# A change to a kernel

A Trainium2 kernel in raw Bass. Each change is traced through the code before it is run; then its result is given, and at the end why.

## The inputs

The reference program's inputs, by name, type and shape:

~~~text
L0_attn_hidden_states: float32 [16, 512, 256]
L0_attn_qkv_w: float32 [768, 256]
L0_attn_q_norm_w: float32 [256]
L0_attn_k_norm_w: float32 [256]
L0_attn_lr_proj_w: float32 [12, 256]
L0_attn_lr_proj_b: float32 [12]
L0_attn_w0: float32 [4, 128, 64]
L0_attn_w1: float32 [4, 64, 128]
L0_attn_w2: float32 [4, 128, 64]
L0_ffn_centroids: float32 [16, 256]
L0_ffn_expert_biases: float32 [16]
L0_ffn_Wr: float32 [16, 256, 256]
L0_ffn_br: float32 [16, 256]
L0_ffn_Ws: float32 [2, 256, 256]
L0_ffn_bs: float32 [2, 256]
L1_attn_gamma: float32 [256]
L1_attn_w_qkv: float32 [256, 3072]
L1_attn_w_out: float32 [1024, 256]
L1_ffn_weight: float32 [256, 256]
L1_ffn_alpha: float32 [1]
L1_ffn_bias: float32 [256]
~~~

## The kernel

This version passes the check below. Parts that the changes do not touch are left out, as marked.

~~~python
from contextlib import ExitStack
import concourse.bass as bass
from concourse import mybir
F32 = mybir.dt.float32
F32R = mybir.dt.float32r
ALU = mybir.AluOpType
ACT = mybir.ActivationFunctionType
AX = mybir.AxisListType
P = 128
D = 256
KD = D // P
NE = 16
NS = 2
FH, FD, FM = 4, 64, 128
H, DH = 16, 64
S = 512
TB = S // P
HP = H // 2
# ... lines 19 to 21 left out
class Step:
    def __init__(self, reg, scale, const):
        self.reg, self.scale, self.const = reg, scale, const
    def __add__(self, d):
        return Step(self.reg, self.scale, self.const + d)
    def slot(self, ring):
        assert self.reg is None or self.scale % ring == 0
        return self.const % ring
    def within(self, lo, hi):
        return True if self.reg is not None else lo <= self.const < hi
# ... lines 32 to 34 left out
def after(eng, sem, per, step, k):
    value = step.times(per, k)
    if step.reg is not None:
        assert step.scale * per + per * step.const + k > 0
        eng.wait_ge(sem, value)
    elif value > 0:
        eng.wait_ge(sem, value)
class Early:
    def __init__(self, nc, ctx):
# ... lines 44 to 47 left out
        self.wout = [w[:, n:n + m].rearrange("p (q n) -> p q n", q=HP) for w in self.halves]
        self.xT = [ctx.enter_context(nc.sbuf_tensor(f"xT_{p}", [P, KD, S], F32R)) for p in ("hi", "lo")]
        self.outs = ctx.enter_context(nc.sbuf_tensor("outs", [P, 2, S], F32))
        self.gamma1 = ctx.enter_context(nc.sbuf_tensor("gamma1", [P, KD], F32))
        self.xt_in, self.gamma_in, self.xh_act, self.xl_dve = [
            ctx.enter_context(nc.semaphore(n)) for n in ("xt_in", "gamma_in", "xh_act", "xl_dve")]
class Kept:
    def __init__(self, nc, ctx, tiles, jobs):
        def sb(name, shape, dt=F32):
            return ctx.enter_context(nc.sbuf_tensor(name, shape, dt))
# ... lines 58 to 66 left out
class Ahead:
    RING = 6
    def __init__(self, nc, ctx, io, part):
        self.acc = ctx.enter_context(nc.sbuf_tensor("acc_s", [P, self.RING, U, D], F32))
        self.x = ctx.enter_context(nc.sbuf_tensor("x_s", [P, self.RING, U, D], F32))
        self.a_in = [ctx.enter_context(nc.semaphore(f"a_in{i}_s")) for i in range(self.RING)]
# ... lines 73 to 98 left out
def need(eng, sem, per, n, k):
    if per * n + k > 0 and n >= 0:
        eng.wait_ge(sem, per * n + k)
def route(nc, io, rows, part, region, jobs, kept, ahead, wr, raw, bias_bc):
# ... lines 103 to 105 left out
    XR, XN, XT, RW = 3, 5, 8, 2
    spare = rows.shape[0] - NE * region
    with ExitStack() as ctx:
        def sb(name, shape, dt=F32):
            return ctx.enter_context(nc.sbuf_tensor(f"{name}_a", shape, dt))
        def sem(name):
            return ctx.enter_context(nc.semaphore(f"{name}_a"))
        def bank(name, n=1):
            return ctx.enter_context(nc.psum_tensor(f"{name}_a", [P, n, 512], F32))
# ... lines 115 to 128 left out
        before = sb("before", [P, P], F32R)
# ... lines 130 to 151 left out
        qn, acc = ahead.x[:, 0:2], ahead.x[:, 2:4]
# ... lines 153 to 173 left out
        small_in = [sem(f"small_in{i}") for i in range(7)]
        raw_in = [sem(f"raw_in{i}") for i in range(RW)]
        x_in = [sem(f"x_in{i}") for i in range(XR)]
        stored = [sem(f"stored{i}") for i in range(2)]
        sent = [sem(f"sent{i}") for i in range(XN)]
        (const_in, const_pool, const_dve, w1_act, wr_act, wr_dve, tern_dve, tern_pe, ln_dve, ln_pool, ln_act, t_pe,
         t_act, r_pe, r_act, r_dve, z_pool, zs_dve, zq_dve, q_pe, q_act, g_pe, g_act, g_dve, b_pe, b_act,
         rt_dve, rt_act, c_pe, tb_dve, ends_in) = map(sem, (
# ... lines 182 to 197 left out
        def _(sp):
# ... lines 199 to 221 left out
            for v in steps:
# ... lines 223 to 238 left out
                if 0 <= u < NU:
                    need(sp, b_act, 1, u, 1)
                    sp.dma_start(part[u], acc[:, u % 2]).then_inc(stored[u % 2], 16)
# ... lines 242 to 255 left out
        def _(g):
# ... lines 257 to 289 left out
            for v in steps:
                f2 = v + 2
                if 0 <= f2 < NU:
                    need(g, zs_dve, 1, f2, 1)
                    need(g, zq_dve, 3, f2 - 4, 1)
                    g.tensor_tensor(sums[:, f2 % 4, :, FH:FH + 1], sums[:, f2 % 4, :, FH:FH + 1], eps[:, 4:4 + U].unsqueeze(2),
                                    ALU.add).then_inc(z_pool, 1)
# ... lines 297 to 299 left out
                if v % 2 == 1 and 0 <= (v + 5) // 2 < GN:
# ... lines 301 to 303 left out
                    g.tensor_tensor(rstd[:, a % 2, 0], mv[:, a % 2, :, 1], eps[:, 0:TB], ALU.add).then_inc(ln_pool, 1)
# ... lines 305 to 308 left out
        def _(a):
# ... lines 310 to 317 left out
            for v in steps:
# ... lines 319 to 330 left out
                if 0 <= u < NU:
# ... lines 332 to 336 left out
                    a.activation(acc[:, u % 2].rearrange("p a b -> p (a b)"), psB[:, 0], ACT.Identity,
# ... lines 338 to 371 left out
        def _(v_):
# ... lines 373 to 378 left out
            def rest_of_weights():
                v.wait_ge(small_in[IN_S], 32)
                chain(v.tensor_tensor(wshare[:], raw_s[:, :, 0], raw_s[:, :, 1], ALU.add))
                chain(v.tensor_scalar(wshare[:], wshare[:], 1.0 / NS, None, ALU.mult))
                for k in range(KD):
                    chain(v.tensor_tensor(wshare[:, k, k * P:(k + 1) * P], wshare[:, k, k * P:(k + 1) * P], kept.ident[:], ALU.add))
                v.wait_ge(small_in[IN_B], 16 * NS * KD)
                chain(v.tensor_tensor(mean_b[:], raw_b[:, :, 0], raw_b[:, :, 1], ALU.add))
                chain(v.tensor_scalar(mean_b[:], mean_b[:], 1.0 / NS, None, ALU.mult))
            def ternary_delta():
                v.wait_ge(small_in[IN_T], 16)
                chain(v.tensor_reduce(delta[:, 0:1], raw_t[:].rearrange("p k n -> p (k n)"), AX.X, ALU.add, apply_absolute_value=True))
# ... lines 391 to 397 left out
            def hidden_product(u, p):
                c = 2 * u + p
                need(v, g_act, 1, c, 1)
                v.scalar_tensor_tensor(out=th[:, c % 8], in0=th[:, c % 8], scalar=1.0, in1=psG[:, :, 0:U * P],
                                       op0=ALU.add, op1=ALU.mult).then_inc(g_dve, 1)
# ... lines 403 to 414 left out
            def choose(q):
                s, r = small[:, q % 2], q % 2
                here = slice(q * TB, (q + 1) * TB)
                need(v, rt_act, 1, q, 1)
                route_op(q, 3, v.tensor_reduce(s[:, 1], expo[:, r], AX.X, ALU.add))
                route_op(q, 4, v.reciprocal(kept.share[0][:, here], s[:, 1]))
# ... lines 421 to 426 left out
            def choose_second(q):
                s, r = small[:, q % 2], q % 2
                here = slice(q * TB, (q + 1) * TB)
                route_op(q, 9, v.scalar_tensor_tensor(out=prob[:, r], in0=one[:, r, 0], scalar=-2.0, in1=prob[:, r],
                                                      op0=ALU.mult, op1=ALU.add))
# ... lines 432 to 436 left out
                route_op(q, 15, v.tensor_tensor(mask[:, r], one[:, r, 0], one[:, r, 1], ALU.add))
            def settle_places(q):
                r, here = q % 2, slice(q * TB, (q + 1) * TB)
                need(v, c_pe, 2, q, 1)
                route_op(q, 16, v.tensor_tensor(spot[:, r], psC[:, 0, 0:TB * NE].rearrange("p (t e) -> p t e", t=TB),
                                                in_tiles(ebase[:], TB), ALU.add))
                route_op(q, 17, v.tensor_tensor(one[:, r], one[:, r], spot[:, r].unsqueeze(1).to_broadcast([P, TOP, TB, NE]), ALU.mult))
                route_op(q, 18, v.tensor_reduce(kept.place_f[:, :, here], one[:, r], AX.X, ALU.add))
# ... lines 445 to 450 left out
            def make_tables():
                need(v, c_pe, 2, GN - 1, 2)
                tables(v.tensor_tensor(ends_u[:], psC[:, 0, 0:NE], ebase[:], ALU.add))
                tables(v.tensor_scalar(counts_i[:, 0:NE], psC[:, 0, 0:NE], float(P - 1), None, ALU.add))
                tables(v.tensor_scalar(counts_i[:, NE:2 * NE], counts_i[:, 0:NE], P.bit_length() - 1, None, ALU.arith_shift_right))
                tables(v.tensor_copy(tiles_f[:, 0], counts_i[:, NE:2 * NE]))
                tables(v.tensor_scalar(kept.step[:], tiles_f[:, 0], float(P), -float(region), ALU.mult, ALU.add))
                tables(v.tensor_tensor_scan(tiles_f[:, 1], masks[:, 2, 0:NE], tiles_f[:, 0], 0.0, ALU.mult, ALU.add))
# ... lines 459 to 462 left out
                v.tensor_reduce(jobs_f[:, 0], upto[:, 0], AX.X, ALU.add).then_inc(tb_dve, 1)
# ... lines 464 to 467 left out
                tables(v.tensor_reduce(jobs_f[:, 1], upto[:, 1], AX.X, ALU.add))
                tables(v.scalar_tensor_tensor(out=jobs_f[:, 2], in0=jobs_f[:, 0], scalar=float(region), in1=jcol[:, 2:4],
                                              op0=ALU.mult, op1=ALU.add))
                v.scalar_tensor_tensor(out=jobs_u[:, 1], in0=jobs_f[:, 1], scalar=-float(P), in1=jobs_f[:, 2],
                                       op0=ALU.mult, op1=ALU.add).then_inc(tb_dve, 1)
            def weights_low(c):
                if 0 <= c < 16:
                    at = weights_of_experts(c)
                    v.wait_ge(wr_act, c + 1)
# ... lines 477 to 483 stand in the diff
                    hidden_product(s, 0)
                if 0 <= f1 < NU:
                    need(v, z_pool, 2, f1, 2)
                    root = roots[:, f1 % 4]
                    v.scalar_tensor_tensor(out=qs[:, f1 % 4, 0], in0=root[:, :, FH:FH + 1].to_broadcast([P, U, FH]),
                                           scalar=1e-5, in1=root[:, :, 0:FH], op0=ALU.mult, op1=ALU.add).then_inc(zq_dve, 1)
                    need(v, zq_dve, 3, f1, 1)
                    v.reciprocal(qs[:, f1 % 4, 1], qs[:, f1 % 4, 0]).then_inc(zq_dve, 1)
                    need(v, zq_dve, 3, f1, 2)
                    need(v, q_pe, 1, f1 - 2, 1)
                    v.tensor_tensor(qn[:, f1 % 2].rearrange("p t (h d) -> p (t h) d", h=FH),
# ... lines 495 to 500 stand in the diff
                        v.wait_ge(const_in, 16 * 3)
                    at = f3 % GU * U
                    v.tensor_tensor(qw[:, f3 % 3], psR[:, :, 0:D], in_tiles(qw_bc[:], U), ALU.mult).then_inc(r_dve, 1)
                    v.tensor_tensor(score[:, f3 // GU % 2, at:at + U], psR[:, :, D:D + NE], in_tiles(ebias_bc[:], U),
                                    ALU.add).then_inc(r_dve, 1)
                if s % 2 == 1 and 0 <= (s + 5) // 2 < GN:
                    g = (s + 5) // 2
                    need(v, ln_pool, 2, g, 2)
                    v.scalar_tensor_tensor(out=rstd[:, g % 2, 2], in0=mv[:, g % 2, :, 0], scalar=-1.0, in1=rstd[:, g % 2, 1],
# ... lines 510 to 516 left out
                if 0 <= f3 < NU:
                    need(v, r_act, 3, f3, 3)
                    v.tensor_reduce(sums[:, f3 % 4, :, 0:FH], z2[:, f3 % 2].rearrange("p t (h d) -> p t h d", h=FH), AX.X,
                                    ALU.add).then_inc(zs_dve, 1)
# ... lines 521 to 548 left out
        def _(pe):
            pe.wait_ge(const_pool, POOL_CONST)
            def hidden(u, p):
# ... lines 552 to 557 left out
                for w, at in ((w0, 0), (w2, U * P)):
                    for j in range(2):
                        rows_j = slice(j * FD, (j + 1) * FD)
                        mm = pe.matmul(psG[:, j, at:at + U * P], w[rows_j, p],
                                       qt[rows_j, u % 2, p].rearrange("p a b -> p (a b)"), start=True, stop=True)
                mm.then_inc(g_pe, 1)
            for v in steps:
# ... lines 565 to 567 left out
                if 0 <= f4 < NU:
# ... lines 569 to 572 left out
                    for t in range(U):
                        for k in range(KD):
                            mm = pe.transpose(psT[:, 0, (t * KD + k) * P:(t * KD + k + 1) * P],
                                              xn[:, g % XN, at + t, k * P:(k + 1) * P], kept.ident[:])
                    mm.then_inc(t_pe, 1)
                if 0 <= f3 < NU:
# ... lines 579 to 583 left out
                    for t in range(U):
                        for k in range(KD):
                            mm = pe.matmul(psR[:, t, 0:D + NE], xt[:, f3 % XT, t, k], wq[:, k], start=(k == 0), stop=(k == KD - 1))
                    mm.then_inc(r_pe, 1)
                if v % 2 == 0 and 0 <= v // 2 < GN:
# ... lines 589 to 592 left out
                    for d in range(1, TB):
                        mm = pe.matmul(psC[:, 0, d * NE:TB * NE], every[:], picked[:, 0:(TB - d) * NE], start=False,
                                       stop=(d == TB - 1), skip_group_check=True)
                    mm.then_inc(c_pe, 1)
                if 0 <= v < NU:
                    hidden(v, 1)
                if 0 <= f1 < NU:
                    need(pe, zq_dve, 3, f1, 3)
                    need(pe, q_act, 1, f1 - 1, 1)
                    for p in range(FH // 2):
                        for t in range(U):
                            at = (p * U + t) * P
                            mm = pe.transpose(psQ[:, 0, at:at + P], qn[:, f1 % 2, t, p * P:(p + 1) * P], kept.ident[:])
                    mm.then_inc(q_pe, 1)
                if v % 2 == 0 and 0 <= v // 2 < GN:
# ... lines 608 to 611 left out
                    for d in range(1, TB):
                        mm = pe.matmul(psC[:, 0, 0:(TB - d) * NE], every[:], picked[:, d * NE:TB * NE], start=False,
                                       stop=(d == TB - 1), skip_group_check=True)
                    mm.then_inc(c_pe, 1)
                u = v - 1
                if 0 <= u < NU:
# ... lines 618 to 624 left out
                    rows_m = slice(m * P, (m + 1) * P)
# ... lines 626 to 629 left out
                    for j in range(2):
                        mm = pe.matmul(psB[j * FD:(j + 1) * FD, 0], w1[:, 2 * m + j], th[:, first:first + 3:2, j], start=False, stop=True,
                                       skip_group_check=True)
                    mm.then_inc(b_pe, 1)
# ... lines 634 to 636 left out
def experts(nc, io, rows, results, region, jobs, kept, ahead, second, wr, bias_bc):
    with ExitStack() as ctx:
        def sb(name, shape, dt=F32):
            return ctx.enter_context(nc.sbuf_tensor(f"{name}_e", shape, dt))
        def sem(name):
            return ctx.enter_context(nc.semaphore(f"{name}_e"))
        def bank(name, n=1):
            return ctx.enter_context(nc.psum_tensor(f"{name}_e", [P, n, 512], F32))
        XS = 12
# ... lines 646 to 651 left out
        psY = bank("psY", 3)
        x_in = [sem(f"x_in{i}") for i in range(XS)]
        y_out = [sem(f"y_out{i}") for i in range(4)]
        place_pool, t_pe, t_act, t_dve, y_pe, y_dve = map(sem, (
# ... lines 656 to 700 left out
        def _(g):
            g.tensor_copy(moved[:], kept.place_f[:]).then_inc(place_pool, 1)
            for e in range(1, NE):
# ... lines 704 to 706 left out
                g.tensor_tensor(moved[:], moved[:], shift[:], ALU.add).then_inc(place_pool, 1)
# ... lines 708 to 716 left out
        def _(v):
            weights = Offsets(mybir.EngineType.DVE, 0, (NE - 1) * D)
            for n in range(PAIRS + 1):
# ... lines 720 to 723 left out
                if m >= 0:
# ... lines 725 to 729 left out
                    for t in range(U):
                        v.tensor_tensor(ys[:, m % 4, t], psY[:, m % 3, t * D:(t + 1) * D], bias_bc[:, bass.ds(at[t], D)],
                                        ALU.add).then_inc(y_dve, 1)
        @block.tensor
        def _(pe):
            def turn(n):
                if n < PAIRS:
# ... lines 737 to 740 left out
                    for t in range(U):
                        j = n * U + t
                        for k in range(KD):
                            at = (t * KD + k) * P
                            mm = pe.transpose(psT[:, n % 2, at:at + P].bitcast(F32R), xs[:, j % XS, k * P:(k + 1) * P], kept.ident_r[:])
                    mm.then_inc(t_pe, 1)
# ... lines 747 to 749 left out
            for n in range(PAIRS):
# ... lines 751 to 754 left out
                for t in range(U):
# ... lines 756 to 758 left out
                    for k in range(KD):
# ... lines 760 to 763 left out
                        mm = pe.matmul(out, left[1], right[0], start=False, stop=(k == KD - 1))
                mm.then_inc(y_pe, 1)
def settle(nc, io, results, part, xT_dram, base_dram, early, kept, ahead, second, room):
    NU = part.shape[0]
    NW, W = NU // 2, 2 * U
    AR, YR, XR = ahead.RING, 6, 6
    LEAST = 1e-12 * float(D) ** -0.5
    with ExitStack() as ctx:
        def sb(name, shape, dt=F32):
            return ctx.enter_context(nc.sbuf_tensor(f"{name}_s", shape, dt))
        def sem(name):
            return ctx.enter_context(nc.semaphore(f"{name}_s"))
        def bank(name, n=1):
            return ctx.enter_context(nc.psum_tensor(f"{name}_s", [P, n, 512], F32))
        eps = sb("eps", [P, 2, W])
        acc, x, a_in = ahead.acc, ahead.x, ahead.a_in
# ... lines 780 to 793 left out
        y_in = [sem(f"y_in{i}") for i in range(YR)]
        stored = [sem(f"stored{i}") for i in range(2)]
        based = [sem(f"based{i}") for i in range(2)]
        (w_act, w_dve, gamma_dve, const_pool, s_dve, v_dve, f_dve, s_act, p_pe, x_act, t_pe, t_act, f_pe, o_dve) = map(sem, (
# ... lines 798 to 856 left out
        def _(a):
# ... lines 858 to 866 left out
            for w in range(NW + 1):
# ... lines 868 to 881 left out
                if w < NW:
                    need(a, v_dve, 1, w, 1)
# ... lines 884 to 892 left out
        def _(v):
# ... lines 894 to 897 left out
            v.tensor_scalar(early.gamma1[:], early.gamma1[:], 1.0, None, ALU.add).then_inc(gamma_dve, 1)
            v.wait_ge(gamma_dve, 1)
            def split_low(i):
                source, (hi, lo), k = second.pieces[i]
                v.wait_ge(w_act, i + 1)
                if k is None:
# ... lines 904 to 907 left out
            def finish(u):
                if 0 <= u < NU:
# ... lines 910 to 912 left out
                    for t in range(U):
                        v.scalar_tensor_tensor(out=base[:, u % 2, t], in0=psF[:, u % 2, t * D:(t + 1) * D], scalar=factor(u, GAIN, t),
                                               in1=x1[:, u % XR, t], op0=ALU.mult, op1=ALU.add).then_inc(o_dve, 1)
            def gathered(u):
# ... lines 917 to 922 left out
                for t in range(U):
                    n = u * U + t
                    v.scalar_tensor_tensor(out=acc[:, u % AR, t], in0=y[:, u % YR, t, 0], scalar=kept.share[0][:, n:n + 1],
                                           in1=psA[:, u % 4, t * D:(t + 1) * D], op0=ALU.mult, op1=ALU.add).then_inc(s_dve, 1)
                need(v, s_dve, SD, u, 2)
                need(v, o_dve, U, u - XR, U)
                for t in range(U):
                    n = u * U + t
                    v.scalar_tensor_tensor(out=x1[:, u % XR, t], in0=y[:, u % YR, t, 1], scalar=kept.share[1][:, n:n + 1],
                                           in1=acc[:, u % AR, t], op0=ALU.mult, op1=ALU.add).then_inc(s_dve, 1)
# ... lines 933 to 938 left out
            def variances(w):
                need(v, s_dve, SD, 2 * w + 1, SD)
                need(v, s_act, 1, w - 2, 1)
                v.tensor_tensor(vs[:, w % 2], mv[:, w % 2, :, 1].unsqueeze(1).to_broadcast([P, 2, W]), eps[:], ALU.add).then_inc(v_dve, 1)
            def factors(w):
                f, (inverse, other, s) = fac[:, w % 2], [newton[:, i] for i in range(3)]
                need(v, s_act, 1, w, 1)
                v.reciprocal(inverse, root[:, w % 2]).then_inc(f_dve, 1)
                need(v, f_dve, FC, w, 1)
                v.scalar_tensor_tensor(out=other, in0=vs[:, w % 2], scalar=0.5, in1=inverse, op0=ALU.mult, op1=ALU.mult).then_inc(f_dve, 1)
                need(v, f_dve, FC, w, 2)
                v.scalar_tensor_tensor(out=s, in0=root[:, w % 2], scalar=0.5, in1=other, op0=ALU.mult, op1=ALU.add).then_inc(f_dve, 1)
                need(v, f_dve, FC, w, 3)
                v.reciprocal(f[:, 0], s[:, 0]).then_inc(f_dve, 1)
# ... lines 953 to 957 left out
                v.reciprocal(f[:, SCALE], f[:, 2]).then_inc(f_dve, 1)
# ... lines 959 to 979 left out
        def _(pe):
            def parts(u):
                if u < NU:
                    pe.wait_ge(a_in[u % AR], 32 * (u // AR + 1))
                    need(pe, s_dve, SD, u - 4, 2)
                    for t in range(U):
                        pe.matmul(psA[:, u % 4, t * D:(t + 1) * D], kept.ident[:], x[:, u % AR, t], start=True, stop=False,
                                  skip_group_check=True)
                        for m in range(KD):
                            at = (t * KD + m) * P
                            mm = pe.matmul(psA[:, u % 4, at:at + P], acc[:, u % AR, m, t * P:(t + 1) * P], kept.ident[:], start=False,
                                           stop=True, skip_group_check=True)
                    mm.then_inc(p_pe, 1)
            def turn(u):
                need(pe, x_act, U, u, U)
                need(pe, t_act, 1, u - 2, 1)
                for t in range(U):
                    for k in range(KD):
                        at = (t * KD + k) * P
                        mm = pe.transpose(psT[:, u % 2, at:at + P], xr[:, u % 2, t, k * P:(k + 1) * P], kept.ident[:])
                mm.then_inc(t_pe, 1)
            def product(u):
                need(pe, t_act, 1, u, 1)
                need(pe, o_dve, U, u - 2, U)
                for t in range(U):
                    for k in range(KD):
                        out = psF[:, u % 2, t * D:(t + 1) * D]
                        mm = pe.matmul(out, xrt[:, u % 2, t, k], kept.wtern[:, k], start=(k == 0), stop=(k == KD - 1))
                mm.then_inc(f_pe, 1)
# ... lines 1009 to 1017 left out
def phase_b(nc, io, xT_dram, base_dram, early):
    B = base_dram.shape[0]
    NH = B * H
    NP = B * HP
    out_dram = io["out"].rearrange("(b t p) d -> b t p d", t=TB, p=P)
    with ExitStack() as ctx:
        def sb(name, shape, dt=F32):
            return ctx.enter_context(nc.sbuf_tensor(f"{name}_b", shape, dt))
        def sem(name):
            return ctx.enter_context(nc.semaphore(f"{name}_b"))
        inverse_dram = nc.dram_tensor("inverse_dram", [2, 2, S], F32, kind="Internal").ap()
        def bank(name, n=1):
            return ctx.enter_context(nc.psum_tensor(f"{name}_b", [P, n, 512], F32))
        wqkv, wout = early.wqkv, early.wout
        kA = sb("kA", [P, 4, S], F32R)
        qA = sb("qA", [P, 4, S], F32R)
        kB = sb("kB", [DH + TB, 4, S], F32R)
        qB = sb("qB", [DH + TB, 4, S], F32R)
        pf = sb("pf", [P, 2, 2, S])
        pp = [sb(f"pp_{p}", [P, 2, 2, S], F32R) for p in ("hi", "lo")]
        vals = [sb("vals_hi", [P, TB, H, DH + 1], F32R), sb("vals_lo", [P, TB, H, DH], F32R)]
        outs = early.outs
        inverse = sb("inverse", [P, 2, S])
        otf = sb("otf", [P, S])
        spread = sb("spread", [P, 2, 2, TB])
        ot = [sb(f"ot_{p}", [P, HP, S], F32R) for p in ("hi", "lo")]
        xT, xt_in = early.xT, early.xt_in
        acc = sb("acc", [P, TB, D])
        ident = sb("ident", [P, P], F32R)
        own_tile = sb("own_tile", [TB, TB])
# ... lines 1048 to 1063 stand in the diff
        base_in = [sem(f"base_in{t}") for t in range(TB)]
        out_st = [sem(f"out_st{t}") for t in range(TB)]
        READY = 5
        def flat(ap):
            return ap.rearrange("p a b -> p (a b)")
        def value_slots(part, t, half):
            return vals[part][:, t, half * HP:(half + 1) * HP, 0:DH]
        def value_heads(ap):
            return ap.rearrange("p (h d) -> p h d", h=HP)
        UNITS = {0: ("V", 0, 3), 1: ("O", -1, 2), 2: ("O", -1, 3), 3: ("V", 0, 4), 4: ("V", 0, 5),
                 5: ("V", 0, 6), 6: ("V", 0, 7), 7: ("O", -1, 4), 8: ("O", -1, 5), 9: ("O", -1, 6),
                 10: ("O", -1, 7), 11: ("O", 0, 0), 12: ("O", 0, 1), 13: ("V", 1, 0), 14: ("V", 1, 1),
                 15: ("V", 1, 2)}
        def batch(g, d=0):
            return Step(g.reg, 1, g.const // H + d)
        def pair_at(g, d):
            return Step(g.reg, HP, (g.const + d) // 2)
        def unit(g):
            kind, d, number = UNITS[g.const % H]
            b = batch(g, d)
            return (kind, b, number) if b.within(0, B) else None
        def former(g):
            for d in range(1, H):
# ... lines 1087 to 1092 stand in the diff
        def q_unit(g):
            p = pair_at(g, 2)
            return p if g.const % 2 == 0 and p.within(0, NP) else None
        block = ctx.enter_context(nc.Block())
        def for_steps(eng, step):
            for g in range(-3, H):
                step(Step(None, H, g))
            if B > 2:
                with eng.Fori(1, B - 1) as it:
                    for h in range(H):
                        step(Step(it, H, h))
            for g in range(H * (B - 1), NH + 11):
                step(Step(None, H, g))
        @block.sync
        def _(sp):
            def load_x(b):
                sp.dma_start(raw_x.bitcast(F32), xT_dram[b.times(1)]).then_inc(xt_in, 16)
            def load_base(b, t):
                after(sp, out_st[t], 16, b + -1, 16)
# ... lines 1112 to 1118 stand in the diff
                    sp.dma_start(spread[:, r, j], inverse[row:row + 1, r].rearrange("a (p t) -> a p t", p=P)[0:1])\
                        .then_inc(spread_in[j], 16)
            sp.dma_start(fbias_bc[:], io["fbias"].partition_broadcast(P)).then_inc(fb_in, 16)
            def step(g):
                p = q_unit(g)
                if p is not None:
                    two = slice(2 * p.slot(2), 2 * p.slot(2) + 2)
                    after(sp, kq_act, 4, p, 2)
                    sp.dma_start(kA[DH:2 * DH, two].bitcast(F32), kA[0:DH, two].bitcast(F32)).then_inc(dup_k, 16)
                if g.const % 2 == 0:
                    spread_sums(g)
                if p is not None:
                    after(sp, kq_act, 4, p, 4)
                    sp.dma_start(qB[0:DH, two].bitcast(F32), qA[0:DH, two].bitcast(F32)).then_inc(dup_q, 16)
                done = pair_at(g, -3)
                if g.const % H == 11 and g.within(0, NH) and batch(g, 1).within(0, B):
# ... lines 1135 to 1141 stand in the diff
                                     spread[:, r]).then_inc(inv_out, 16)
                        after(sp, inv_out, 16, done, 16)
                        for j in range(2):
                            sp.dma_start(inverse[j * DH:(j + 1) * DH, r],
                                         inverse_dram[r, j].partition_broadcast(DH)).then_inc(inv_in, 16)
                    spread_sums(g)
                def last_unit(g):
                    kind, b, number = unit(g) or ("", None, 0)
                    return (b, number - TB) if kind == "O" and number >= TB else (None, None)
                if g.reg is None and g.const == 0:
# ... lines 1152 to 1154 left out
                if b is not None:
                    after(sp, o_dve, 8, b, TB + t + 1)
                    sp.dma_start(out_dram[b.times(1), t], acc[:, t]).then_inc(out_st[t], 16)
                b, t = last_unit(g + -1)
                if b is not None and (b + 1).within(0, B):
                    load_base(b + 1, t)
            for_steps(sp, step)
            for t in range(TB):
                sp.wait_ge(out_st[t], 16 * B)
        @block.gpsimd
        def _(pool):
# ... lines 1166 to 1168 left out
            pool.memset(vals[0][:, :, :, DH:DH + 1].bitcast(F32), 1.0).then_inc(ready, 1)
# ... lines 1170 to 1173 left out
            def step(g):
                def low(c):
                    if c == 0:
                        after(pool, ph_act, 1, g, 1)
                    else:
                        after(pool, ph_dve, 1, g, 1)
                    pool.tensor_tensor(pp[1][:, c], pf[:, c], pp[0][:, c].bitcast(F32), ALU.subtract).then_inc(pl_pool, 1)
                p = pair_at(g, -5)
                if g.const % 2 == 1 and p.within(0, NP):
                    after(pool, ot_act, 1, p, 1)
                    pool.tensor_tensor(ot[1][:, p.slot(HP)], otf[:], ot[0][:, p.slot(HP)].bitcast(F32),
                                       ALU.subtract).then_inc(ot_pool, 1)
                if g.within(0, NH):
# ... lines 1187 to 1193 stand in the diff
                if g.within(0, NH):
                    low(1)
            for_steps(pool, step)
        @block.scalar
        def _(a):
            def rows_high(b, source):
                after(a, xt_in, 16, b, 16)
                a.activation(xT[0][:], source.bitcast(F32), ACT.Copy).then_inc(xh_act, 1)
            def step(g):
                def exp(c):
                    after(a, st_pe, 2, g, c + 1)
                    after(a, pl_pool, 2, g + -1, c + 1)
                    a.activation(pf[:, c], psS[:], ACT.Exp).then_inc(exp_act, 1)
                def high():
                    after(a, exp_act, 2, g, 1)
                    after(a, pv_pe, 2, g + -1, 1)
                    a.activation(pp[0][:, 0], pf[:, 0], ACT.Copy).then_inc(ph_act, 1)
                def values_high():
                    if unit(g) is not None and unit(g)[0] == "V":
                        kind, b, number = unit(g)
                        half, t = number // TB, number % TB
                        after(a, v_pe, 8, b, number + 1)
                        after(a, pv_pe, 2, Step(b.reg, H, (b.const - 1) * H + half * 8 + 7), 2)
                        if number == 0 and b.reg is None and b.const == 0:
                            a.wait_ge(ready, READY)
                        a.activation(value_slots(0, t, half), value_heads(psY[:, 0]), ACT.Copy).then_inc(v_act, 1)
                here, p = g.within(0, NH), q_unit(g)
                def part(dst, j, scale):
                    a.activation(dst[0:DH, 2 * p.slot(2) + j], psX[j * DH:(j + 1) * DH, 0], ACT.Copy,
                                 scale=scale).then_inc(kq_act, 1)
                if p is not None:
                    after(a, kq_pe, 2, p, 1)
                    after(a, st_pe, 2, g + -1, 2)
# ... lines 1227 to 1233 left out
                if m.within(0, NH):
                    q, r, j = pair_at(m, 0), pair_at(m, 0).slot(2), m.const % 2
                    mine, other = slice(j * DH, (j + 1) * DH), slice((1 - j) * DH, (1 - j) * DH + 1)
                    values, total = slice(0, DH), slice(DH, DH + 1)
                    after(a, pv_pe, 2, m, 2)
                    after(a, nm_pool, 1, q + -2, 1)
                    a.activation(inverse[other, r], psV[total, m.slot(2)], ACT.Copy).then_inc(nm_act, 1)
                    a.activation(outs[mine, r], psV[values, m.slot(2)], ACT.Copy).then_inc(nm_act, 1)
                if p is not None:
                    after(a, kq_pe, 2, p, 2)
                    part(qA, 0, DH ** -0.5)
                    part(qA, 1, DH ** -0.5)
                done = pair_at(g, -4)
                if g.const % 2 == 0 and done.within(0, NP):
                    after(a, nm_pool, 1, done, 1)
                    if done.slot(HP) < HP // 2:
                        after(a, o_pe, 8, batch(g + -4, -1), TB)
                    else:
                        after(a, o_pe, 8, batch(g + -4), 1)
                        if done.slot(HP) >= HP - KD and batch(g).within(0, B):
                            after(a, xl_dve, KD, batch(g), KD)
                    a.activation(ot[0][:, done.slot(HP)], otf[:], ACT.Copy).then_inc(ot_act, 1)
                values_high()
                if g.const % H == 12 and g.within(0, NH) and batch(g, 1).within(0, B):
                    after(a, kq_pe, 2, pair_at(g, 2), 2)
                    rows_high(batch(g, 1), raw_x)
            for_steps(a, step)
# ... lines 1261 to 1266 stand in the diff
            def step(g):
                p = q_unit(g)
                def low(dst, hi, j, k, scale):
                    slot = 2 * p.slot(2) + j
                    after(v, kq_act, 4, p, k)
                    v.scalar_tensor_tensor(out=dst(slot), in0=psX[j * DH:(j + 1) * DH, 0], scalar=scale,
                                           in1=hi[0:DH, slot].bitcast(F32), op0=ALU.mult,
                                           op1=ALU.subtract).then_inc(kq_dve, 1)
                if p is not None:
                    for j in range(2):
                        low(lambda slot: kB[0:DH, slot], kA, j, j + 1, 1.0)
                n = g + 1
                def maximum(c):
                    after(v, sn_pe, 2, n, c + 1)
                    v.tensor_reduce(negmax[:, n.slot(2), 2 * c:2 * c + 2], psN[:], AX.X, ALU.max,
                                    negate=True).then_inc(mx_dve, 1)
                if n.within(0, NH):
                    maximum(0)
                t = g.const % H - 3
                if 0 <= t < TB and batch(g, -1).within(0, B):
                    b = batch(g, -1)
                    if b.reg is None and b.const == 0:
                        v.wait_ge(fb_in, 16)
                    after(v, o_dve, 8, b, t + 1)
                    v.tensor_tensor(acc[:, t], acc[:, t], fbias_bc[:], ALU.add).then_inc(fb_dve, 1)
                if g.const % H == 13 and g.within(0, NH) and batch(g, 1).within(0, B):
                    rows_low(batch(g, 1), raw_x, 1)
                if n.within(0, NH):
                    maximum(1)
                if g.within(0, NH):
                    after(v, exp_act, 2, g, 2)
                    after(v, pv_pe, 2, g + -1, 2)
                    v.tensor_copy(pp[0][:, 1], pf[:, 1]).then_inc(ph_dve, 1)
                def row():
                    if n.within(0, NH):
                        after(v, mt_pe, 1, n, 1)
                        v.tensor_tensor(qB[DH:DH + TB, n.slot(4)].rearrange("r (t p) -> r t p", t=TB),
                                        psN[0:TB, 0, 0:P].unsqueeze(1).to_broadcast([TB, TB, P]),
                                        own_tile[:].unsqueeze(2).to_broadcast([TB, TB, P]), ALU.mult).then_inc(mr_dve, 1)
                def q_low(j):
                    if p is not None:
                        low(lambda slot: qA[DH:2 * DH, slot], qA, j, j + 3, DH ** -0.5)
                q_low(0)
                if g.const % 2 == 0:
                    row()
                q_low(1)
                if unit(g) is not None:
                    kind, b, number = unit(g)
                    half, t = number // TB, number % TB
                    if kind == "V":
                        after(v, v_act, 8, b, number + 1)
                        v.tensor_tensor(value_slots(1, t, half), value_heads(psY[:, 0]),
# ... lines 1319 to 1324 stand in the diff
                            after(v, fb_dve, TB, b, t + 1)
                        v.tensor_tensor(acc[:, t], psY[:, 0, 0:D], acc[:, t], ALU.add).then_inc(o_dve, 1)
                if g.const % 2 == 1:
                    row()
# ... lines 1329 to 1335 stand in the diff
                    v.reciprocal(spread[:, r], spread[:, r]).then_inc(nm_dve, 1)
            v.wait_ge(ready, READY)
            v.tensor_copy(ident[:], otf[:, 0:P]).then_inc(const_dve, 1)
            for_steps(v, step)
        @block.tensor
        def _(pe):
            def three(out, left, right, start, stop):
                (lh, ll), (rh, rl) = left, right
                pe.matmul(out, lh, rh, start=start, stop=False)
                pe.matmul(out, lh, rl, start=False, stop=False)
                return pe.matmul(out, ll, rh, start=False, stop=stop)
# ... lines 1347 to 1350 left out
            def kq(g, p, which):
                if p is None:
                    return
                first = (1 if which == 0 else 0) * H * DH + p.slot(HP) * P
                b = Step(p.reg, 1, p.const // HP)
                if which == 0:
                    after(pe, xl_dve, KD, b, KD)
                    after(pe, kq_dve, 4, p + -1, 4)
                else:
                    after(pe, kq_dve, 4, p, 2)
                for k in range(KD):
                    cols = slice(first, first + P)
                    mm = three(psX[:, 0], (wqkv[0][:, k, cols], wqkv[1][:, k, cols]),
                               (xT[0][:, k], xT[1][:, k]), k == 0, k == KD - 1)
                mm.then_inc(kq_pe, 1)
            def scores(n, c):
                s = n.slot(4)
                if c == 0:
                    p = pair_at(n, 0)
                    after(pe, dup_k, 16, p, 16)
                    after(pe, kq_dve, 4, p, 4)
                    after(pe, mr_dve, 1, n + -1, 1)
                else:
                    after(pe, mx_dve, 2, n, 1)
                for t in range(2):
                    i = 2 * c + t
                    mm = pe.matmul(psN[:, t], qA[:, s, i * P:(i + 1) * P], kA[:, s], start=True, stop=True)
                mm.then_inc(sn_pe, 1)
            def scores_t(g, c):
                s = g.slot(4)
                if c == 0:
                    after(pe, mr_dve, 1, g, 1)
                    after(pe, dup_q, 16, pair_at(g, 0), 16)
                    after(pe, exp_act, 2, g + -1, 2)
                else:
                    after(pe, exp_act, 2, g, 1)
                for t in range(2):
                    keys = slice((2 * c + t) * P, (2 * c + t + 1) * P)
                    pe.matmul(psS[:, t], kA[:, s, keys], qA[:, s], start=True, stop=False)
                    mm = pe.matmul(psS[:, t], kB[:, s, keys], qB[:, s], start=False, stop=True)
                mm.then_inc(st_pe, 1)
            def weigh(g, c):
                h, b = g.const % H, batch(g)
                after(pe, ph_dve if c else ph_act, 1, g, 1)
                after(pe, v_dve, 8, b, TB * (h // 8) + 2 * c + 2)
                if c == 0:
                    after(pe, nm_act, 2, g + -2, 2)
                for t in range(2):
                    i = 2 * c + t
                    pe.matmul(psV[0:DH + 1, g.slot(2)], values(0, h, i), pp[0][:, c, t], start=(i == 0), stop=False)
                    pe.matmul(psV[0:DH, g.slot(2)], values(1, h, i), pp[0][:, c, t], start=False, stop=False)
                after(pe, pl_pool, 2, g, c + 1)
                for t in range(2):
                    i = 2 * c + t
# ... lines 1405 to 1411 stand in the diff
                        k, fb, n = former(g)
                        after(pe, v_dve if k == "V" else o_dve, 8, fb, n + 1)
                    rows = slice(t * P, (t + 1) * P)
                    if kind == "V":
                        after(pe, xl_dve, KD, b, KD)
                        cols = slice(2 * H * DH + half * S, 2 * H * DH + (half + 1) * S)
                        for k in range(KD):
                            mm = three(psY[:, 0], (xT[0][:, k, rows], xT[1][:, k, rows]),
                                       (wqkv[0][:, k, cols], wqkv[1][:, k, cols]), k == 0, k == KD - 1)
                        mm.then_inc(v_pe, 1)
                    else:
                        after(pe, ot_pool, 1, Step(b.reg, HP, b.const * HP + 4 * half + 3), 1)
                        for q in range(4 * half, 4 * half + 4):
                            mm = three(psY[:, 0, 0:D], (ot[0][:, q, rows], ot[1][:, q, rows]),
                                       (wout[0][:, q], wout[1][:, q]), q == 4 * half, q == 4 * half + 3)
                        mm.then_inc(o_pe, 1)
            def step(g):
                here, n, m = g.within(0, NH), g + 1, g + -1
                first = g.reg is None and g.const == -3
# ... lines 1431 to 1434 left out
                if n.within(0, NH):
                    scores(n, 0)
                if m.within(0, NH):
# ... lines 1438 to 1440 left out
                if n.within(0, NH):
# ... lines 1442 to 1445 left out
                    shared(g)
                if here:
                    weigh(g, 0)
                if n.within(0, NH):
                    if n.reg is None and n.const == 0:
                        pe.wait_ge(const_dve, 2)
                    after(pe, mx_dve, 2, n, 2)
                    pe.matmul(psN[0:TB, 0, 0:P], negmax[:, n.slot(2)], ident[:], start=True, stop=True).then_inc(mt_pe, 1)
                if g.const % 2 == 0:
                    shared(g)
# ... lines 1456 to 1461 stand in the diff
    region = N + P
    jobs = 2 * ((TOP * N + NE * (P - 1)) // P // 2 + 1)
    spare = jobs - TOP * N // P
    rows = nc.dram_tensor("rows_dram", [NE * region + spare * P, D], F32, kind="Internal").ap()
    results = nc.dram_tensor("results_dram", [jobs * P, D], F32, kind="Internal").ap()
    part = nc.dram_tensor("part_dram", [N // P // U, P, U, D], F32, kind="Internal").ap()
    xT = nc.dram_tensor("xT_dram", [B, P, KD, S], F32, kind="Internal").ap()
    base = nc.dram_tensor("base_dram", [B, P, TB, D], F32, kind="Internal").ap()
    with ExitStack() as ctx:
        early = Early(nc, ctx)
# ... lines 1472 to 1518 left out
~~~

## The check

Each version is built for the chip and then run in the instruction-level simulator with its race detector on. The run must end, and the outputs must be finite and agree with the reference within bounds. A version can fail by a data race, a semaphore race, a deadlock, NaN or inf, wrong values, a read of memory that it has not written, or a refusal by the build. The simulator fills memory that was never written with NaN and refuses most reads of bytes that still belong to an earlier tile.

## Change 1, to the kernel above

~~~diff
--- before.py
+++ after.py
@@ -477,7 +477,6 @@
                     v.tensor_tensor(wr[1][at], raw[:, c % RW], wr[0][at].bitcast(F32), ALU.subtract).then_inc(wr_dve, 1)
             for s in steps:
                 f1, f3, f4 = s + 1, s + 3, s + 4
-                weights_low(s - 3)
                 if s == NU - 1:
                     make_tables()
                 if 0 <= s < NU:
@@ -495,6 +494,7 @@
                                     qw[:, f1 % 3].rearrange("p t (h d) -> p (t h) d", h=FH),
                                     qs[:, f1 % 4, 1].rearrange("p t h -> p (t h)").unsqueeze(2).to_broadcast([P, U * FH, FD]),
                                     ALU.mult).then_inc(zq_dve, 1)
+                weights_low(s - 3)
                 if 0 <= f3 < NU:
                     need(v, r_act, 3, f3, 2)
                     if f3 == 0:
@@ -1048,16 +1048,17 @@
         raw_x = ot[0][:, HP - KD:HP]
         fbias_bc = sb("fbias_bc", [P, D])
         negmax = sb("negmax", [P, 2, TB], F32R)
+        ones = sb("ones", [P, P])
         psN = bank("psN", 2)
         psS = bank("psS", 2)
         psV = bank("psV", 2)
         psX = bank("psX")
         psY = bank("psY")
         (ready, const_dve, kq_pe, kq_act, kq_dve, dup_k, dup_q, sn_pe, mx_dve, mt_pe, mr_dve,
-         st_pe, exp_act, ph_act, ph_dve, pl_pool, pv_pe, nm_act, nm_dve, nm_pool, inv_out, inv_in, ot_act, ot_pool, v_pe, v_act, v_dve, o_pe, o_dve) = map(sem, (
+         st_pe, exp_act, ph_act, ph_dve, pl_pool, pv_pe, nm_act, nm_dve, nm_pool, inv_out, inv_in, ot_act, ot_pool, one_dve, all_pe, all_dve, v_pe, v_act, v_dve, o_pe, o_dve) = map(sem, (
              "ready", "const_dve", "kq_pe", "kq_act", "kq_dve", "dup_k", "dup_q", "sn_pe",
              "mx_dve", "mt_pe", "mr_dve", "st_pe", "exp_act", "ph_act", "ph_dve", "pl_pool", "pv_pe", "nm_act", "nm_dve", "nm_pool", "inv_out", "inv_in", "ot_act",
-             "ot_pool", "v_pe", "v_act", "v_dve", "o_pe", "o_dve"))
+             "ot_pool", "one_dve", "all_pe", "all_dve", "v_pe", "v_act", "v_dve", "o_pe", "o_dve"))
         fb_in, fb_dve = map(sem, ("fb_in", "fb_dve"))
         xh_act, xl_dve = early.xh_act, early.xl_dve
         spread_in = [sem(f"spread_in{j}") for j in range(2)]
@@ -1087,6 +1088,12 @@
                 if unit(g + -d) is not None:
                     return unit(g + -d)
             return None
+        def is_last(p):
+            return p.reg is None and p.const == NP - 1
+        def ends(g):
+            return unit(g) is not None and unit(g)[0] == "O" and unit(g)[1].reg is None and unit(g)[1].const == B - 1 and unit(g)[2] >= TB
+        def last_sums(t):
+            return (psS[:, 0], psS[:, 1], psX[:, 0], psY[:, 0])[t][:, 0:D]
         def k_unit(g):
             p = pair_at(g, 3)
             return p if g.const % 2 == 1 and p.within(0, NP) else None
@@ -1112,7 +1119,7 @@
                 sp.dma_start(acc[:, t], base_dram[b.times(1), :, t, :]).then_inc(base_in[t], 16)
             def spread_sums(g):
                 m = g + -1
-                if m.within(0, NH):
+                if m.within(0, NH) and not is_last(pair_at(m, 0)):
                     j, pair = m.const % 2, pair_at(m, 0)
                     row, r = (1 - j) * DH, pair.slot(2)
                     after(sp, nm_act, 4, pair, 2 * j + 1)
@@ -1135,7 +1142,7 @@
                     after(sp, o_pe, 8, batch(g, -1), 8)
                     load_x(batch(g, 1))
                 if g.const % 2 == 1:
-                    if done.within(0, NP):
+                    if done.within(0, NP) and not is_last(done):
                         r = done.slot(2)
                         after(sp, nm_dve, 1, done, 1)
                         sp.dma_start(inverse_dram[r].rearrange("j (p t) -> p j t", p=P),
@@ -1187,7 +1194,10 @@
                     low(0)
                 p = pair_at(g, -4)
                 if g.const % 2 == 0 and p.within(0, NP):
-                    after(pool, inv_in, 32, p, 32)
+                    if is_last(p):
+                        pool.wait_ge(all_dve, 2)
+                    else:
+                        after(pool, inv_in, 32, p, 32)
                     after(pool, nm_act, 4, p, 4)
                     after(pool, ot_pool, 1, p + -1, 1)
                     pool.tensor_tensor(otf[:], outs[:, p.slot(2)], inverse[:, p.slot(2)], ALU.mult).then_inc(nm_pool, 1)
@@ -1261,6 +1271,7 @@
         @block.vector
         def _(v):
             v.memset(kB[DH:DH + TB].bitcast(F32), 1.0).then_inc(const_dve, 1)
+            v.memset(ones[:], 1.0).then_inc(one_dve, 1)
             def rows_low(b, source, k):
                 after(v, xh_act, 1, b, 1)
                 v.tensor_tensor(xT[1][:, k], source[:, k].bitcast(F32), xT[0][:, k].bitcast(F32), ALU.subtract).then_inc(xl_dve, 1)
@@ -1319,6 +1330,10 @@
                                         value_slots(0, t, half).bitcast(F32), ALU.subtract).then_inc(v_dve, 1)
                     else:
                         after(v, o_pe, 8, b, number + 1)
+                        if ends(g):
+                            after(v, fb_dve, TB, b, t + 1)
+                            v.tensor_tensor(acc[:, t], last_sums(t), acc[:, t], ALU.add).then_inc(o_dve, 1)
+                            return
                         if half == 0:
                             after(v, base_in[t], 16, b, 16)
                         else:
@@ -1329,7 +1344,11 @@
                 if g.const % H == 12 and g.within(0, NH) and batch(g, 1).within(0, B):
                     rows_low(batch(g, 1), raw_x, 0)
                 done = pair_at(g, -3)
-                if g.const % 2 == 1 and done.within(0, NP):
+                if g.const % 2 == 1 and done.within(0, NP) and is_last(done):
+                    v.wait_ge(all_pe, 1)
+                    for j in range(2):
+                        v.reciprocal(inverse[j * DH:(j + 1) * DH, done.slot(2)], psN[j * DH:(j + 1) * DH, j]).then_inc(all_dve, 1)
+                elif g.const % 2 == 1 and done.within(0, NP):
                     for j in range(2):
                         after(v, spread_in[j], 16, done, 16)
                     r = done.slot(2)
@@ -1405,7 +1424,7 @@
                     mm = pe.matmul(psV[0:DH + 1, g.slot(2)], values(0, h, i), pp[1][:, c, t], start=False, stop=(i == TB - 1))
                 mm.then_inc(pv_pe, 1)
             def shared(g):
-                if unit(g) is not None:
+                if unit(g) is not None and not ends(g):
                     kind, b, number = unit(g)
                     half, t = number // TB, number % TB
                     if former(g) is not None:
@@ -1456,6 +1475,26 @@
                 elif not first:
                     kq(g, k_unit(g), 0)
             for_steps(pe, step)
+            r, tiles = (NP - 1) % 2, [slice(t * P, (t + 1) * P) for t in range(TB)]
+            pe.wait_ge(one_dve, 1)
+            pe.wait_ge(nm_act, 4 * NP - 1)
+            pe.wait_ge(mr_dve, NH)
+            for j in range(2):
+                row = (1 - j) * DH
+                mm = pe.matmul(psN[:, j], ones[row:row + 1], inverse[row:row + 1, r], start=True, stop=True)
+            mm.then_inc(all_pe, 1)
+            pe.wait_ge(exp_act, 2 * NH)
+            pe.wait_ge(kq_act, 4 * NP)
+            pe.wait_ge(kq_dve, 4 * NP)
+            pe.wait_ge(o_dve, 8 * (B - 1) + TB)
+            pe.wait_ge(ot_pool, NP - 1)
+            for t in range(TB):
+                for k in range(HP // 2, HP - 1):
+                    three(last_sums(t), (ot[0][:, k, tiles[t]], ot[1][:, k, tiles[t]]), (wout[0][:, k], wout[1][:, k]), k == HP // 2, False)
+            pe.wait_ge(ot_pool, NP)
+            for t in range(TB):
+                three(last_sums(t), (ot[0][:, HP - 1, tiles[t]], ot[1][:, HP - 1, tiles[t]]), (wout[0][:, HP - 1], wout[1][:, HP - 1]),
+                      False, True).then_inc(o_pe, 1)
 def two_layers(nc, **io):
     N = io["x"].shape[0]
     B = N // S
~~~

### Trace

1. The diff by hunk.
 - Hunks 1 and 2 (`route`, DVE): `weights_low(s - 3)` moves from the head of the step to after the `qn` multiply. It touches `wr`, `raw`, `wr_act`, `wr_dve`.
 - Hunk 3 (`phase_b`): new SBUF tensor `ones` [P, P] F32, and semaphores `one_dve`, `all_pe`, `all_dve`.
 - Hunk 4: helpers `is_last`, `ends`, `last_sums` over psS, psX and psY.
 - Hunks 5 and 6 (SP): the spread and inverse DMAs are skipped for pair NP-1.
 - Hunk 7 (Pool): pair NP-1 waits `all_dve` 2 in place of `inv_in`.
 - Hunk 8: `ones` memset.
 - Hunks 9 and 10 (DVE): final adds from `last_sums`, and reciprocal straight from psN.
 - Hunks 11 and 12 (PE): `shared` skips the ending units, and a tail follows `for_steps`.

2. `weights_low` move. For c = s-3 it waits `wr_act >= c + 1`, then subtracts `raw[:, c % 2]` and increments `wr_dve`. c = 0 comes at s = 3 and c = 15 at s = 18, once each as before. Could the products now ahead of it need `wr_dve`? Printed `hidden_product` needs `g_act`, and the q chain needs `z_pool`, `q_pe` and its own `zq_dve`. None of these names `wr`. The ACT lines between are left out, so only the printed side closes.

3. Sums of the last pair. Head NH-2 has j = 0, so ACT writes its total to `inverse[64:65, r]`; head NH-1 writes `inverse[0:1, r]`. The increments for the pair are 4(NP-1)+1 (total j=0), +2, +3 (total j=1), +4. PE waits `nm_act` 4*NP-1, which is exactly +3. The tail reads `row = (1 - j) * DH`, so 64 then 0, matching. `ones[row:row+1]` starts at the same partition; both operands are F32 at legal row starts 64 and 0. The output psN[:, j] is 512 fp32, one bank. The memset is covered by `one_dve` 1.

4. psN reuse. `row()` reads psN[0:4, 0] and increments `mr_dve` once per head; PE waits NH. The maxima were waited as `mx_dve` 2 before the mt matmul. The new matmuls meet no open reader. The reciprocals wait `all_pe` 1, attached to the second matmul, and matmuls complete in order. They write `inverse[0:64]` from bank 0 and `inverse[64:128]` from bank 1, so each head's rows get its own sum. The older Pool read of that `inverse` slot is behind `after(a, nm_pool, 1, q + -2, 1)` on ACT, and so behind `all_pe`.

5. Is there a cycle at the end? DVE reaches `wait_ge(all_pe, 1)` at g = NH+1 (done = (NH-2)//2 = NP-1). Before it, in the same step, it does O unit 2 of batch B-1. PE at NH+2 does unit 3, waiting for `o_dve` 8(B-1)+3, already given. Units 4 to 7 sit at NH+7 to NH+10 and are skipped by `not ends(g)`. PE then reaches the tail and gives `all_pe`. DVE continues to NH+2, giving `o_dve` 8(B-1)+4, which the PE tail waits for. Pool at NH+2 takes `all_dve` 2 and gives `nm_pool`; ACT at NH+2 gives `ot_act`; Pool at NH+3 gives `ot_pool` NP. The printed waits form no cycle.

6. Last sums. PE waits `exp_act` 2NH (psS), `kq_act` and `kq_dve` 4NP (psX), and `o_dve` (psY). Slots 4, 5, 6 need pairs to NP-2, hence `ot_pool` NP-1; slot 7 needs NP. Each t owns a bank and starts only at k = 4, so no start clears another sum. `o_pe` rises to 8(B-1)+5..8, which the DVE adds wait for one at a time. While DVE reads psS[:, 0], PE writes psS[:, 1], a different bank. The early `return` at NH+7 to NH+10 skips nothing live: done there is at least NP+2 and n is past NH. SP stores wait `o_dve` 8(B-1)+TB+t+1, which is met.

7. SP skips. m = NH-2 and NH-1 both give pair NP-1, so neither posts `spread_in`. DVE's other branch does not wait for it for that pair. `inv_in` for NP-1 is waited by nobody. No count is shared with a later pair. In the Fori the last batch is excluded, so `reg is None` is a sound test.

8. Space. `ones` costs 128 * 4 = 512 bytes per partition, in a phase full of large tensors. The bytes for `phase_b`:
 - kA, qA, kB, qB: 4 * 8192 = 32768.
 - pf 8192: 40960. pp 2 * 8192: 57344.
 - vals_hi 4*16*65*4 = 16640, and vals_lo 16384: 90368.
 - inverse 4096: 94464. otf 2048: 96512. spread 64: 96576.
 - ot 2 * 16384: 129344. acc 4096: 133440. ident 512: 133952.
 - own_tile 16, fbias_bc 1024, negmax 32: 135024.

9. `Early` is live too. Its weight halves (allocation left out) hold wqkv, KD * 3072 = 6144 columns by the slices `2 * H * DH + ...`, and wout, HP * D = 2048 columns. That is 8192 * 4 = 32768 each, 65536 for hi and lo. xT is 2 * 4096 = 8192, outs 4096, gamma1 8. Together 77832. Before the change: 135024 + 77832 = 212856.

10. The limit. The Trainium skill's page on SBUF gives 224 KiB active less 16 KiB of descriptor scratch, about 208 KiB, or 212992 bytes. The old version fits with 136 bytes to spare, and padding own_tile and gamma1 to 32 bytes still fits. With `ones` the sum is 213368, which is 376 bytes over. Nothing in the diff shrinks another tensor: `spread`, `ident` and `inverse` all stay, since other pairs use them. All `sb` calls stand in one ExitStack, so none is freed before `ones` is taken. Fewer partitions in kB and own_tile save nothing, because bytes are reserved on all partitions.

11. Weighing. Ordering, banks, counts and values of the new tail all close on printed lines. The space sum does not: the allocation of `phase_b` exceeds the usable partition by 376 bytes, and that is met at build time, before any instruction runs. What stays uncertain is the exact carve-out and the hidden `Early` lines; the old total lying just below 212992 agrees with both. The forecast is a refusal by the build for lack of SBUF space.

Verdict before the run: the build refuses it (chance of passing: 17 in 100).

### Result

The version passed the check. It also gave the right result on a Trainium2 chip.

## Why change 1 passed

A near version failed with a data race:

~~~text
RaceCondition: Single-core race (core 0)
READ(acc_b) without proper synchronization with prior op WRITE(acc_b) which is DVE instruction #3545, but this READ is only synchronized with DVE instructions through #3544.
Prior Instruction I-17305 : DVE TensorTensor wait:S[o_dve_b]>=121 out=[dt.float32@acc_b_set:[[1024, 128], [1, 256]]] in=[dt.float32@acc_b_set:[[1024, 128], [1, 256]], dt.float32@fbias_bc_b_set:[[256, 128], [1, 256]]] op=AluOpType.add  update:S[fb_dve_b]++1
[cut]
~~~

From that version to this one:

~~~diff
--- before.py
+++ after.py
@@ -1332,4 +1332,5 @@
                         after(v, o_pe, 8, b, number + 1)
                         if ends(g):
+                            after(v, fb_dve, TB, b, t + 1)
                             v.tensor_tensor(acc[:, t], last_sums(t), acc[:, t], ALU.add).then_inc(o_dve, 1)
                             return
~~~

The riskiest place is the shortened path at the end. For the last four output units DVE runs `v.tensor_tensor(acc[:, t], last_sums(t), acc[:, t], ALU.add)` and then `return`, so it never reaches the `after(v, fb_dve, TB, b, t + 1)` of the ordinary path. The bias add writes the same `acc[:, t]` and increments `fb_dve`. The branch therefore needs its own copy of that wait, and has it.

The near version differs only in lacking it. Its message names the bias add, `I-17305`, waiting `o_dve_b` >= 121 = 8 * 15 + 1, so batch 15, t = 0, as the write left unordered. The reader is not named; likely it is the final add for t = 0. With the line, that add waits `fb_dve` 4 * 15 + 1 = 61. The `o_pe` wait before it counts PE work and does not cover this write.

The rule comes from the message: DVE program order did not count as synchronization. The Trainium skill's Vector engine page also says DRAIN does not make a same-engine read-after-write safe. It measured stale reads between consecutive ops and says one intervening op removes them. Here other bias adds stand between, so chip harm in the near version is doubtful and not run. The passing version gave the right result on a chip.

The trace in hindsight. Step 10 went wrong: "213368, which is 376 bytes over". The recounted tensors do give 212856 before and 213368 after, yet the build accepted the version. The step turned the SBUF page's "≈208 KiB usable" into an exact limit of 212992 for this build and took a fit with 136 bytes to spare as support. If the sum is right, the build accepted more than the page figure; why is not shown. The code prints no reserve, and the page gives 224 KiB as active, so a 376-byte excess over an approximate figure was weak ground for a confident refusal.

Step 6 was incomplete. It closed the final adds on `o_pe` alone and never asked who last wrote their other input, `acc[:, t]`. The printed `fb_dve` increment on the bias add, the early `return`, and the added `after(v, fb_dve, TB, b, t + 1)` show the dependency and its cure. The other counts checked, among them `nm_act` 4*NP-1, hold.

To carry over. When a new branch returns before the ordinary path, list each wait it bypasses and check each operand's last writer, same-engine writers included. Do not forecast a refusal from a few hundred bytes over an approximate capacity.
